# A change to a kernel

A Trainium2 kernel in raw Bass. Each change is traced through the code before it is run; then its result is given, and at the end why.

## The inputs

From the reference program:

~~~python
kernel_name = 'mk_flamingo_gated_d1_seqx_r8_32d50c'
~~~

The reference program's inputs, by name, type and shape:

~~~text
x: float32 [8, 256, 128]
ctx_1024: float32 [8, 256, 128]
g_xattn: float32 [1]
g_ffn: float32 [1]
L0_ffn_Wqkv: float32 [6, 128, 3072]
L0_ffn_q_scale: float32 [6, 64]
L0_ffn_k_scale: float32 [6, 64]
L0_ffn_Wo: float32 [6, 1024, 128]
L0_ffn_ln_g: float32 [6, 128]
L0_ffn_ln_b: float32 [6, 128]
L0_ffn_W1: float32 [6, 128, 682]
L0_ffn_b1: float32 [6, 682]
L0_ffn_W2: float32 [6, 341, 128]
L0_ffn_b2: float32 [6, 128]
~~~

## The kernel

This version passes the check below. Parts that the changes do not touch are left out, as marked.

~~~python
from contextlib import ExitStack
import concourse.bass as bass
from concourse import mybir
F32 = mybir.dt.float32
BF16 = mybir.dt.bfloat16
ALU = mybir.AluOpType
ACT = mybir.ActivationFunctionType
AX_X = mybir.AxisListType.X
P = 128
NB = 8
SEQ = 256
TILES = SEQ // P
D = 128
DEPTH = 6
HEADS = 16
DH = 64
HALF = DH // 2
WIN = 32
NWT = P // WIN
INNER = HEADS * DH
BLK = INNER // P
FF = int(D * 4 * 2 / 3)
FC = [(0, 128), (128, 128), (256, FF - 256)]
ONE = FF - 256
CH = 512
HPC = CH // DH
NBL = NB * DEPTH
EPS = 1e-5
QK_SCALE = 8.0
CHUNKS = [(0, 0), (0, 1), (0, 2), (0, 3), (1, 0), (0, 4), (0, 5), (1, 4), (1, 5), (1, 1), (1, 2), (1, 3)]
ROPES = [c for c in CHUNKS if c[1] < 4]
VALUES = [c for c in CHUNKS if c[1] > 3]
T1S = 12
T2S = 6
BLOCKS = [((0, 2), (1, 3)), ((1, 3), (0, 2))]
SQS = 4
LO, HI = slice(0, D // 2), slice(D // 2, D)
PARTS = [(0, 4), (4, 8), (8, 12), (12, 16)]
def flamingo_kernel(nc, x, ctx, g_xattn, g_ffn, wqkv, q_scale, k_scale, wo, ln_g, ln_b, w1, b1, w2, b2,
                    c_cos, c_sin, c_mask, c_ident, out):
    x_v = x.rearrange("b (t p) d -> p (b t) d", p=P)
    ctx_v = ctx.rearrange("b (t p) d -> p (b t) d", p=P)
    out_v = out.rearrange("b (t p) d -> p (b t) d", p=P)
    with ExitStack() as es:
        def sb(name, shape, dtype=F32):
            return es.enter_context(nc.sbuf_tensor(name, shape, dtype))
        def bank(name, shape):
            return es.enter_context(nc.psum_tensor(name, shape, F32))
        def sem(name):
            return es.enter_context(nc.semaphore(name))
        Wqkv = sb("Wqkv", [P, 2, 3 * INNER])
        Wo = sb("Wo", [P, 2, BLK, D])
        W1 = sb("W1", [P, 2, 2 * FF])
        W2 = sb("W2", [P, 2, len(FC), D])
        B1 = sb("B1", [P, DEPTH, 2, len(FC)])
        G = sb("G", [P, DEPTH])
        Bt = sb("Bt", [P, DEPTH])
        TA = sb("TA", [P, DEPTH, TILES * 2 * DH])
        TB = sb("TB", [P, DEPTH, TILES * 2 * DH])
        mask = sb("mask", [P, TILES, 2 * WIN])
        cosc = sb("cosc", [P, TILES * 2 * DH])
        sinc = sb("sinc", [P, TILES * 2 * DH])
        maskb = sb("maskb", [P, TILES, 2 * WIN], BF16)
        ident = sb("ident", [P, P])
        identb = sb("identb", [P, P], BF16)
        negh = sb("negh", [P, NB * TILES])
        gates = sb("gates", [P, 2])
        tg = sb("tg", [P, 2])
        X1 = sb("X1", [P, NB * TILES, D])
        YF = sb("YF", [P, NB, SEQ + 1])
        SQ = sb("SQ", [P, SQS, CH])
        SSQ = sb("SSQ", [P, TILES, 2, HEADS])
        RC = sb("RC", [P, TILES, 2, HEADS])
        RN = sb("RN", [P, TILES, 2, HEADS])
        T1 = sb("T1", [P, T1S, CH])
        T2 = sb("T2", [P, T2S, CH])
        QT = sb("QT", [P, BLK, SEQ])
        KT = sb("KT", [P, BLK, WIN + SEQ])
        V = sb("V", [P, 3, TILES, INNER])
        PB = sb("PB", [P, TILES, HEADS, 2 * WIN])
        NMX = sb("NMX", [P, TILES, HEADS])
        SS = sb("SS", [P, TILES, HEADS])
        RS = sb("RS", [P, TILES, HEADS])
        PT = sb("PT", [P, TILES, 2, HEADS, WIN])
        PW = sb("PW", [P, TILES, 3, HEADS, WIN])
        OTS = sb("OTS", [P, BLK, SEQ])
        XS = sb("XS", [P, 2, SEQ + 1])
        XN = sb("XN", [P, TILES, D])
        XNT = sb("XNT", [P, SEQ])
        BS = sb("BS", [P, TILES, 6])
        MV = sb("MV", [P, TILES, 2])
        RV = sb("RV", [P, TILES])
        NMR = sb("NMR", [P, TILES])
        G1 = sb("G1", [P, 2, SEQ])
        U = sb("U", [P, len(FC), SEQ])
        pt = PT[:, :, :, :, :].rearrange("p t a i q -> p (t a i q)")
        BSa = pt[:, 0:NB * TILES * 6].rearrange("p (i n) -> p i n", n=6)
        MVa = pt[:, 128:128 + NB * TILES * 2].rearrange("p (i n) -> p i n", n=2)
        RVa = pt[:, 192:192 + NB * TILES]
        CTX = T2[:, 0:4, :].rearrange("p a n -> p (a n)").rearrange("p (k d) -> p k d", d=D)
        Y = V[:, 2, :, :].rearrange("p t n -> p (t n)").rearrange("p (k d) -> p k d", d=D)
        QS = QT[:, 0:3, :].rearrange("p a n -> p (a n)").rearrange("p (l n) -> p l n", l=DEPTH)
        XCT = [OTS[:, 2 * i:2 * i + 2, :].rearrange("p a n -> p (a n)") for i in range(2)]
        Us = [OTS[:, 4 + 2 * i:6 + 2 * i, :].rearrange("p a n -> p (a n)") for i in range(2)]
        Gs = [PB[:, i, 0:HPC, :].rearrange("p h n -> p (h n)") for i in range(2)]
        KB = [bank(f"KB{i}", [P, CH]) for i in range(2)]
        TQ = bank("TQ", [P, 2, CH])
        SP = bank("SP", [P, 2, BLK, 2 * WIN])
        FP = [SP[:, i, :, :].rearrange("p k n -> p (k n)") for i in range(2)]
        M0 = bank("M0", [P, CH])
        M1 = bank("M1", [P, CH])
        HB = [M1, M0, M1]
        x_in = [sem(f"x_in{i}") for i in range(4)]
        ctx_in = [sem(f"ctx_in{i}") for i in range(4)]
        ident_in = sem("ident_in")
        gates_in = sem("gates_in")
        const_in = sem("const_in")
        scale_in = sem("scale_in")
        small_in = sem("small_in")
        ffn_in = sem("ffn_in")
        wqkv_in = sem("wqkv_in")
        w_in = sem("w_in")
        wo_in = sem("wo_in")
        zeroed = sem("zeroed")
        tanh_done = sem("tanh_done")
        tab_done = sem("tab_done")
        f_stats = sem("f_stats")
        f_mv = sem("f_mv")
        f_eps = sem("f_eps")
        f_rv = sem("f_rv")
        f_xn = sem("f_xn")
        f_tr = sem("f_tr")
        f_ev = sem("f_ev")
        f_h = sem("f_h")
        f_gelu = sem("f_gelu")
        f_u = sem("f_u")
        f_o = sem("f_o")
        f_x1 = sem("f_x1")
        bf_done = sem("bf_done")
        xt_mm = sem("xt_mm")
        yf_in = sem("yf_in")
        chunk_mm = sem("chunk_mm")
        v_evac = sem("v_evac")
# ... lines 144 to 182 left out
        y_ready = sem("y_ready")
        out_mm = sem("out_mm")
        o_ready = sem("o_ready")
        out_done = sem("out_done")
        def wide(ap, dim, n):
            shape = list(ap.shape)
            shape[dim] = n
            return ap.broadcast_to(shape)
        def batch(n):
            b = n % NB
            return slice(b * TILES, (b + 1) * TILES)
        def layer(n):
            return n // NB
        def after(eng, s, count):
            if count > 0:
                eng.wait_ge(s, count)
        def quarter(i):
            return slice(4 * i, 4 * i + 4)
        def live(n):
            return 0 <= n < NBL
        def either(eng, *users):
            for n, s, count in users:
                if live(n):
                    eng.wait_ge(s, count)
                    return
        def bank_read(eng, n, i):
            if i < 0:
                n, i = n - 1, i + len(CHUNKS)
            if not live(n):
                return
            if CHUNKS[i] in ROPES:
                eng.wait_ge(rope_done, 8 * n + ROPES.index(CHUNKS[i]) + 1)
            else:
                eng.wait_ge(v_evac, 4 * n + VALUES.index(CHUNKS[i]) + 1)
        block = es.enter_context(nc.Block())
        @block.sync
        def _(sp):
            for i in range(4):
                sp.dma_start(X1[:, quarter(i), :], x_v[:, quarter(i), :]).then_inc(x_in[i], 16)
            sp.dma_start(ident[:, :], c_ident).then_inc(ident_in, 16)
            sp.dma_start(gates[:, 0:1], wide(g_xattn.rearrange("(a n) -> a n", a=1), 0, P)).then_inc(gates_in, 16)
            sp.dma_start(gates[:, 1:2], wide(g_ffn.rearrange("(a n) -> a n", a=1), 0, P)).then_inc(gates_in, 16)
            sp.dma_start(QS[:, :, 0:DH], wide(q_scale.rearrange("(a l) d -> a l d", a=1), 0, P)).then_inc(scale_in, 16)
            sp.dma_start(QS[:, :, DH:2 * DH], wide(k_scale.rearrange("(a l) d -> a l d", a=1), 0, P)
                         ).then_inc(scale_in, 16)
            sp.dma_start(cosc[:, :], c_cos).then_inc(const_in, 16)
            sp.dma_start(sinc[:, :], c_sin).then_inc(const_in, 16)
            sp.dma_start(mask[:, :, :].rearrange("p t n -> p (t n)"), c_mask).then_inc(const_in, 16)
            sp.dma_start(G[:, :], ln_g).then_inc(small_in, 16)
            sp.dma_start(Bt[:, :], ln_b).then_inc(small_in, 16)
            sp.dma_start(B1[:, :, :, :].rearrange("p l h c -> p (l h c)"), b1).then_inc(small_in, 16)
            def load_qkv(l, third):
                cols = slice(third * INNER, (third + 1) * INNER)
                sp.dma_start(Wqkv[:, l % 2, cols], wqkv[l, :, cols]).then_inc(wqkv_in, 16)
            def load_wo(l):
                sp.dma_start(Wo[:, l % 2, :, :], wo[l, :, :].rearrange("(k p) d -> p k d", p=P)).then_inc(wo_in, 16)
            def load_ffn(l):
                sp.dma_start(W1[:, l % 2, :], w1[l, :, :]).then_inc(ffn_in, 16)
                for c, (f0, fn) in enumerate(FC):
                    sp.dma_start(W2[0:fn, l % 2, c, :], w2[l, f0:f0 + fn, :]).then_inc(ffn_in, 16)
                sp.dma_start(W2[ONE:ONE + 1, l % 2, 2, :], b2[l:l + 1, :]).then_inc(ffn_in, 16)
# ... lines 244 to 253 left out
            def place(half, w, v, column):
                sp.dma_start(PW[WIN * v:WIN * v + WIN, :, column, :, :],
                             PT[WIN * w:WIN * w + WIN, :, half, :, :]).then_inc(pw_in, 16)
            def places(m):
                sp.wait_ge(p_turned, 2 * m + 2)
                sp.wait_ge(zeroed, 6)
                after(sp, ot_mm, 2 * m)
                for w in range(NWT):
                    place(1, w, w, w % 2)
                for w in range(1, NWT):
                    place(0, w, w - 1, 1 if w % 2 else 2)
                sp.dma_start(PW[WIN * (NWT - 1):P, 0, 2, :, :], PT[0:WIN, 1, 0, :, :]).then_inc(pw_in, 16)
            for m in range(NBL):
                places(m)
                l = m // NB + 1
                if 2 <= l < DEPTH:
                    if 1 <= m % NB <= 3:
                        sp.wait_ge(wqkv_in, 16 * 3 * l)
# ... lines 272 to 281 left out
            for i, (t0, t1) in enumerate(PARTS):
                sp.wait_ge(o_ready, i + 1)
                sp.dma_start(out_v[:, t0:t1, :], X1[:, t0:t1, :]).then_inc(out_done, 16)
            sp.wait_ge(out_done, 16 * len(PARTS))
        @block.tensor
        def _(pe):
            mm, tr = pe.matmul, pe.transpose
            def turn_in(b):
                if not 0 <= b < NB:
                    return
                pe.wait_ge(f_xn, b + 1)
                if b % 2 == 0:
                    pe.wait_ge(ctx_in[b // 2], 16)
                after(pe, f_ev, b - 1)
                for t in range(TILES):
                    tr(TQ[:, b % 2, t * P:(t + 1) * P], Y[:, b * TILES + t, :], ident[:, :])
                    last = tr(TQ[:, b % 2, SEQ + t * P:SEQ + (t + 1) * P], CTX[:, b * TILES + t, :], ident[:, :])
                last.then_inc(f_tr, 1)
            def hidden(b):
                if not 0 <= b < NB:
                    return
                pe.wait_ge(f_ev, b + 1)
                after(pe, f_u, b - 1)
                for f in range(TILES):
                    last = mm(FP[b % 2][:, f * SEQ:(f + 1) * SEQ], XCT[b % 2][:, SEQ + f * P:SEQ + (f + 1) * P],
                              XCT[b % 2][:, 0:SEQ], start=True, stop=True)
                last.then_inc(f_h, 1)
            def mixed(b):
                if not 0 <= b < NB:
                    return
                pe.wait_ge(f_u, b + 1)
                after(pe, f_x1, b - 1)
                for t in range(TILES):
                    for f in range(TILES):
                        last = mm(KB[b % 2][:, t * D:(t + 1) * D],
                                  Us[b % 2][:, f * SEQ + t * P:f * SEQ + (t + 1) * P], CTX[:, b * TILES + f, :],
                                  start=(f == 0), stop=(f == TILES - 1))
                last.then_inc(f_o, 1)
            def turn_y(b):
                if not 0 <= b < NB:
                    return
                pe.wait_ge(y_ready, b + 1)
                after(pe, yf_in, b - 1)
                for t in range(TILES):
                    last = tr((M0, M1)[b % 2][:, t * P:(t + 1) * P], Y[:, b * TILES + t, :], ident[:, :])
                last.then_inc(xt_mm, 1)
            pe.wait_ge(ident_in, 16)
            for b in range(NB + 3):
                turn_in(b)
                hidden(b - 1)
                mixed(b - 3)
                turn_y(b - 5)
            pe.wait_ge(const_in, 16 * 3)
            pe.wait_ge(f_x1, NB)
            pe.wait_ge(bf_done, 2)
            def step(n):
                turn(n - 2, 7)
                qkv(n - 1, 7)
                sims(n - 2, 1, 1)
                sims(n - 2, 1, 2)
                sims(n - 2, 1, 3)
                qkv(n - 1, 8)
                qkv(n - 1, 9)
                ffn_in_mm(n - 4, 0)
                qkv(n - 1, 10)
                ffn_in_mm(n - 4, 1)
                attend(n - 3, 1, 0)
                qkv(n - 1, 11)
                attend(n - 3, 1, 1)
                ffn_in_mm(n - 4, 2)
                project(n - 3, 0)
                qkv(n, 0)
                project(n - 3, 1)
                turn(n - 1, 0)
                qkv(n, 1)
                turn(n - 1, 1)
                turn(n - 1, 2)
                qkv(n, 2)
                turn_xs(n - 3)
                sims(n - 1, 0, 0)
                turn(n - 1, 3)
                qkv(n, 3)
                turn(n - 1, 4)
                sims(n - 1, 0, 1)
                sims(n - 1, 0, 2)
                sims(n - 1, 0, 3)
                turn(n - 1, 5)
                turn(n - 1, 6)
                qkv(n, 4)
                ffn_out_mm(n - 4)
                turn_xn(n - 3)
                attend(n - 2, 0, 0)
                sims(n - 1, 1, 0)
                attend(n - 2, 0, 1)
                qkv(n, 5)
                qkv(n, 6)
                if n == 0:
                    turn_y(6)
                    turn_y(7)
            def qkv(n, i):
                if not live(n):
                    return
                t, c = CHUNKS[i]
                if i == 0:
                    if n < NB:
                        pe.wait_ge(yf_in, n + 1)
                    else:
                        pe.wait_ge(y_ready, n + 1)
                    pe.wait_ge(wqkv_in, 16 * 3 * (layer(n) + 1))
                bank_read(pe, n, i - 2)
                mm(KB[i % 2][:, :], YF[:, n % NB, t * P:(t + 1) * P], Wqkv[:, layer(n) % 2, c * CH:(c + 1) * CH],
                   start=True, stop=True).then_inc(chunk_mm, 1)
            def tq_free(evacuated, count):
                after(pe, evacuated, min(count, (8 if evacuated is tq_evac else 2) * NBL))
            def turn(m, g):
                if not live(m):
                    return
                pe.wait_ge(qk_ready, 8 * m + g + 1)
                if g == 0:
                    tq_free(ot_evac, 2 * (m - 2) + 2)
                    tq_free(tq_evac, 8 * m + -1)
                elif g == 1:
                    tq_free(ot_evac, 2 * (m - 2) + 2)
                    tq_free(tq_evac, 8 * m + 0)
                elif g == 2:
                    tq_free(tq_evac, 8 * m + 1)
                elif g == 3:
                    tq_free(tq_evac, 8 * m + 2)
                elif g == 4:
                    tq_free(tq_evac, 8 * m + 3)
                elif g == 5:
                    tq_free(tq_evac, 8 * m + 4)
                elif g == 6:
                    tq_free(tq_evac, 8 * m + 5)
                elif g == 7:
                    tq_free(ot_evac, 2 * (m - 1) + 1)
                    tq_free(tq_evac, 8 * m + 6)
                for k in range(4):
                    last = tr(TQ[:, g % 2, k * P:(k + 1) * P],
                              T1[:, (8 * m + g) % T1S, k * P:(k + 1) * P], ident[:, :])
                last.then_inc(tq_mm, 1)
            def sims(m, t, part):
                if not live(m):
                    return
                if part == 0:
                    pe.wait_ge(tq_evac, 8 * m + 4 * t + 3)
                    if m == 0 and t == 0:
                        for a in range(2):
                            mm(SP[:, a, :, :], identb[:, :], wide(maskb[:, t:t + 1, :], 1, BLK), start=True,
                               stop=False, skip_group_check=True)
                    else:
                        pe.wait_ge(masked, 2 * m + t)
                elif part == 2:
                    pe.wait_ge(tq_evac, 8 * m + 4 * t + 4)
                for blk in range(2 * part, 2 * part + 2):
                    for w in range(NWT):
                        for a in range(2):
                            rows = slice(DH * a, DH * a + DH)
                            c = t * P + w * WIN
                            last = mm(SP[WIN * w:WIN * w + WIN, a, blk, :], QT[rows, blk, c:c + WIN],
                                      KT[rows, blk, c:c + 2 * WIN], start=False, stop=True, skip_group_check=True)
                if part == 3:
                    last.then_inc(sims_mm, 1)
            def attend(m, r, phase, part=None):
# ... lines 446 to 459 left out
                for p in range(2) if part is None else (part,):
                    for k in range(2):
                        for b in range(2):
                            block = BLOCKS[phase][b][k]
                            t, rows = block // 2, slice(block % 2 * DH, block % 2 * DH + DH)
                            columns = 3 if block < 3 else 2
                            for a in range(2):
                                blk = 4 * r + 2 * b + p
                                h, i = 2 * blk + a, a * BLK + blk
                                c = p * SEQ + 2 * WIN * block
                                o = TQ[DH * a:DH * a + DH, b, c:c + columns * WIN]
                                last = mm(o.rearrange("p (w q) -> p w q", q=WIN), V[rows, m % 3, t, h * DH:(h + 1) * DH],
                                          PW[rows, t, 0:columns, i, :], start=(phase + p + k == 0), stop=(phase == 1),
                                          skip_group_check=True)
                if part != 0:
                    last.then_inc((at_mm, ot_mm)[phase], 1)
            def project(m, r):
# ... lines 477 to 479 left out
                if r == 0:
                    pe.wait_ge(yf_in, NB)
                    if live(m - 1):
                        pe.wait_ge(u_done, 3 * (m - 1) + 2)
# ... lines 484 to 489 left out
            def turn_xs(q):
                if not live(q):
                    return
                pe.wait_ge(yc_ready, q + 1)
                pe.wait_ge(yf_in, NB)
                if live(q - 1):
                    pe.wait_ge(u_done, 3 * (q - 1) + 3)
                for t in range(TILES):
                    last = tr(M1[:, t * P:(t + 1) * P], XS[:, q % 2, t * P:(t + 1) * P], ident[:, :])
                last.then_inc(xs_mm, 1)
            def turn_xn(q):
                if not live(q):
                    return
                pe.wait_ge(xn_ready, q + 1)
                for t in range(TILES):
                    last = tr(M1[:, t * P:(t + 1) * P], XN[:, t, :], ident[:, :])
                last.then_inc(ft_mm, 1)
            def ffn_in_mm(q, c):
# ... lines 508 to 518 left out
                for half in range(2):
                    last = mm(HB[c][0:fn, half * SEQ:(half + 1) * SEQ],
                              W1[:, layer(q) % 2, half * FF + f0:half * FF + f0 + fn], XNT[:, :],
                              start=True, stop=True)
                last.then_inc(h_mm, 1)
            def ffn_out_mm(q):
                if not live(q):
                    return
                pe.wait_ge(u_done, 3 * q + 3)
                if live(q + 1):
                    pe.wait_ge(yc_ready, q + 1 + 1)
                for k in range(len(FC)):
                    rows = P if k < 2 else ONE + 1
                    last = mm(M0[:, 0:SEQ], W2[0:rows, layer(q) % 2, k, :], U[0:rows, k, :],
                              start=(k == 0), stop=(k == len(FC) - 1))
                last.then_inc(po_mm, 1)
            def turn_out(i):
                pe.wait_ge(y_ready, NBL + 2 * i + 2)
                if i < 2:
                    pe.wait_ge(rope_done, 8 * NBL)
                    pe.wait_ge(v_evac, 4 * NBL)
                else:
                    pe.wait_ge(o_ready, i - 1)
                for k in range(4):
                    b, t = 2 * i + k // 2, k % 2
                    last = tr(KB[i % 2][:, k * P:(k + 1) * P], YF[:, b, t * P:(t + 1) * P], ident[:, :])
                last.then_inc(out_mm, 1)
            for n in range(NBL + 4):
                step(n)
                if n >= NBL + 1:
                    turn_out(n - NBL - 1)
            turn_out(3)
        @block.scalar
        def _(act):
            f = act.activation
            for i in range(4):
                act.dma_start(CTX[:, quarter(i), :], ctx_v[:, quarter(i), :]).then_inc(ctx_in[i], 16)
            for third in range(3):
                cols = slice(third * INNER, (third + 1) * INNER)
                act.dma_start(Wqkv[:, 0, cols], wqkv[0, :, cols]).then_inc(wqkv_in, 16)
            act.wait_ge(gates_in, 16 * 2)
            f(tg[:, :], gates[:, :], ACT.Tanh).then_inc(tanh_done, 1)
            def evac_in(b):
                if not 0 <= b < NB:
                    return
                act.wait_ge(f_tr, b + 1)
                after(act, f_h, b - 1)
                f(XCT[b % 2], TQ[:, b % 2, :], ACT.Copy).then_inc(f_ev, 1)
            def gelu_in(b):
                if not 0 <= b < NB:
                    return
                act.wait_ge(f_h, b + 1)
                after(act, f_u, b - 1)
                f(Gs[b % 2], FP[b % 2], ACT.Gelu).then_inc(f_gelu, 1)
            def evac_in_y(b):
                if not 0 <= b < NB:
                    return
                act.wait_ge(xt_mm, b + 1)
                f(YF[LO, b, 0:SEQ], (M0, M1)[b % 2][LO, 0:SEQ], ACT.Copy)
                f(YF[HI, b, 1:SEQ + 1], (M0, M1)[b % 2][HI, 0:SEQ], ACT.Copy).then_inc(yf_in, 1)
            for b in range(NB + 3):
                evac_in(b)
                gelu_in(b - 1)
                evac_in_y(b - 5)
            act.wait_ge(const_in, 16 * 3)
            f(maskb[:, :, :], mask[:, :, :], ACT.Copy).then_inc(bf_done, 1)
            f(identb[:, :], ident[:, :], ACT.Copy).then_inc(bf_done, 1)
            def step(n):
                square(n - 1, 5)
                exps(n - 2, 1)
                gelu(n - 4, 0)
                square(n - 1, 6)
                gelu(n - 4, 1)
                square(n - 1, 7)
                evac_o(n - 3, 1)
                gelu(n - 4, 2)
                roots(n - 1)
                premask(n - 1, 0)
                square(n, 0)
                evac_turned(n - 1, 0)
                square(n, 1)
                evac_turned(n - 1, 1)
                evac_turned(n - 1, 2)
                square(n, 2)
                evac_turned(n - 1, 3)
                evac_turned(n - 1, 4)
                normalize_xs(n - 3)
                evac_turned(n - 1, 5)
                square(n, 3)
                evac_turned(n - 1, 6)
                square(n, 4)
                premask(n - 1, 1)
                exps(n - 1, 0)
                evac_xn(n - 3)
                evac_o(n - 2, 0)
                evac_v(n, 0)
                evac_v(n, 1)
                evac_turned(n - 1, 7)
                evac_v(n, 2)
                evac_v(n, 3)
                if n == 1:
                    evac_in_y(6)
                    evac_in_y(7)
            def roots(m):
                if not live(m):
                    return
                act.wait_ge(ss_clamped, m + 1)
                act.preload_act_table_set("natural_log_exp_and_others")
                f(RC[:, :, :, :], RC[:, :, :, :], ACT.Ln).then_inc(norms, 1)
                act.wait_ge(norms, m + 1)
                after(act, qk_ready, 8 * m)
                f(RN[:, :, :, :], RC[:, :, :, :], ACT.Exp, scale=-0.5).then_inc(rn_ready, 1)
            def premask(m, t):
                if not live(m) or (m == 0 and t == 0):
                    return
                act.wait_ge(s_shifted, 2 * m + t)
                f(SP[:, :, :, :].rearrange("p a k n -> p (a k) n"), wide(mask[:, t:t + 1, :], 1, HEADS),
                  ACT.Copy).then_inc(masked, 1)
            def normalize_xs(q):
                if not live(q):
                    return
                act.wait_ge(rv_done, q + 1)
                act.wait_ge(nmr_done, q + 1)
                for t in range(TILES):
                    last = f(XN[:, t, :], M1[:, t * P:(t + 1) * P], ACT.Identity, bias=NMR[:, t:t + 1], scale=RV[:, t:t + 1])
                last.then_inc(xn_ready, 1)
            def evac_xn(q):
                if not live(q):
                    return
                act.wait_ge(ft_mm, q + 1)
                act.wait_ge(small_in, 16 * 3)
                f(XNT[:, :], M1[:, 0:SEQ], ACT.Identity, bias=Bt[:, layer(q):layer(q) + 1],
                  scale=G[:, layer(q):layer(q) + 1]).then_inc(xnt_ready, 1)
            def gelu(q, k):
                if not live(q):
                    return
                fn = FC[k][1]
                act.wait_ge(h_mm, 3 * q + k + 1)
                f(G1[0:fn, k % 2, :], HB[k][0:fn, SEQ:2 * SEQ], ACT.Gelu,
                  bias=B1[0:fn, layer(q), 1, k:k + 1]).then_inc(g_ready, 1)
            def evac_o(m, r):
                if not live(m):
                    return
                act.wait_ge(ot_mm, 2 * m + r + 1)
                f(OTS[:, 4 * r:4 * r + 4, :].rearrange("p k n -> p (k n)"),
                  TQ[:, :, :].rearrange("p b n -> p (b n)"), ACT.Copy).then_inc(ot_evac, 1)
            def evac_turned(m, g):
                if not live(m):
                    return
                act.wait_ge(tq_mm, 8 * m + g + 1)
                to, c0 = (QT, g // 4 * P) if g // 2 % 2 == 0 else (KT, WIN + g // 4 * P)
                f(to[:, 4 * (g % 2):4 * (g % 2) + 4, c0:c0 + P],
                  TQ[:, g % 2, :].rearrange("p (k n) -> p k n", k=4), ACT.Copy).then_inc(tq_evac, 1)
            def exps(m, t):
                if not live(m):
                    return
                act.wait_ge(s_shifted, 2 * m + t + 1)
                f(PB[:, t, :, :], PB[:, t, :, :], ACT.Exp).then_inc(p_exp, 1)
            def evac_v(n, i):
                if not live(n):
                    return
                t, c = VALUES[i]
                k = CHUNKS.index((t, c))
                act.wait_ge(chunk_mm, 12 * n + k + 1)
                f(V[:, n % 3, t, (c - 4) * CH:(c - 3) * CH], KB[k % 2][:, :], ACT.Copy).then_inc(v_evac, 1)
            def square(n, i):
                if not live(n):
                    return
                k = CHUNKS.index(ROPES[i])
                act.wait_ge(chunk_mm, 12 * n + k + 1)
                after(act, sq_summed, 8 * n + i + 1 - SQS)
                f(SQ[:, i % SQS, :], KB[k % 2][:, :], ACT.Square).then_inc(sq_done, 1)
            for n in range(NBL + 4):
                step(n)
        @block.vector
        def _(dve):
            tt, ts, stt = dve.tensor_tensor, dve.tensor_scalar, dve.scalar_tensor_tensor
            dve.memset(YF[D // 2:D, :, 0:1], 0.0).then_inc(zeroed, 1)
            dve.memset(XS[D // 2:D, :, 0:1], 0.0).then_inc(zeroed, 1)
            dve.memset(U[P // 2:P, 2, :], 1.0).then_inc(zeroed, 1)
            dve.memset(KT[:, :, 0:WIN], 0.0).then_inc(zeroed, 1)
            def batch_stats(b):
                for i in range(b * TILES, (b + 1) * TILES):
                    last = dve.bn_stats(BSa[:, i, :], X1[:, i, :])
                last.then_inc(f_stats, 1)
            def batch_means(b):
                for i in range(b * TILES, (b + 1) * TILES):
                    last = dve.bn_aggr(MVa[:, i, :], BSa[:, i, :])
                last.then_inc(f_mv, 1)
            def normalize(b, done):
                for i in range(b * TILES, (b + 1) * TILES):
                    last = ts(Y[:, i, :], X1[:, i, :], MVa[:, i, 0:1], RVa[:, i:i + 1], ALU.subtract, ALU.mult)
                last.then_inc(done, 1)
            def quarter_stats(i):
                dve.wait_ge(x_in[i], 16)
                batch_stats(2 * i)
                batch_stats(2 * i + 1)
                dve.wait_ge(f_stats, 2 * i + 2)
                batch_means(2 * i)
                batch_means(2 * i + 1)
            def quarter_in(i):
                dve.wait_ge(f_rv, i + 1)
                normalize(2 * i, f_xn)
                normalize(2 * i + 1, f_xn)
            quarter_stats(0)
            for i in range(4):
                if i < 3:
                    quarter_stats(i + 1)
                quarter_in(i)
            def product(b):
                if not 0 <= b < NB:
                    return
                dve.wait_ge(f_gelu, b + 1)
                after(dve, f_o, b - 1)
                tt(Us[b % 2], FP[b % 2], Gs[b % 2], ALU.mult).then_inc(f_u, 1)
            def residual(b):
                if not 0 <= b < NB:
                    return
                dve.wait_ge(f_o, b + 1)
                stt(out=X1[:, batch(b), :], in0=KB[b % 2][:, 0:TILES * D].rearrange("p (t d) -> p t d", t=TILES),
                    scalar=tg[:, 0:1], in1=X1[:, batch(b), :], op0=ALU.mult, op1=ALU.add).then_inc(f_x1, 1)
                dve.wait_ge(f_x1, b + 1)
                batch_stats(b)
                dve.wait_ge(f_stats, NB + b + 1)
                batch_means(b)
            def normed(b):
                if not 0 <= b < NB:
                    return
                dve.wait_ge(f_rv, 4 + b + 1)
                normalize(b, y_ready)
            dve.wait_ge(tanh_done, 1)
            for b in range(NB + 3):
                product(b)
                residual(b - 2)
                normed(b - 3)
            def step(n):
                inverse_sums(n - 2, 1)
                gated(n - 4, 0)
                squares_sum(n - 1, 6)
                gated(n - 4, 1)
                squares_sum(n - 1, 7)
                rope(n - 1, 6)
                rope(n - 1, 7)
                turned(n - 2, 0)
                turned(n - 2, 1)
                rope(n, 0)
                gated(n - 4, 2)
                add_heads(n - 3)
                rope(n, 1)
                stats(n - 3)
                squares_sum(n, 0)
                rope(n, 2)
                maxima(n - 1, 0)
                shifts(n - 1, 0)
                rope(n, 3)
                rope(n, 4)
                sums(n - 1, 0)
                add_ffn(n - 4)
                inverse_sums(n - 1, 0)
                squares_sum(n, 1)
                squares_sum(n, 2)
                squares_sum(n, 3)
                squares_sum(n, 4)
                maxima(n - 1, 1)
                shifts(n - 1, 1)
                rope(n, 5)
                sums(n - 1, 1)
                squares_sum(n, 5)
            def add_heads(m):
                if not live(m):
                    return
                dve.wait_ge(pj_mm, m + 1)
                tt(XS[LO, m % 2, 0:SEQ], M0[LO, 0:SEQ], YF[LO, m % NB, 0:SEQ], ALU.add)
                tt(XS[HI, m % 2, 1:SEQ + 1], M0[HI, 0:SEQ], YF[HI, m % NB, 1:SEQ + 1], ALU.add).then_inc(yc_ready, 1)
            def turned(m, t):
                if not live(m):
                    return
                dve.wait_ge(p_ready, 2 * m + t + 1)
                after(dve, pw_in, 16 * 8 * m)
                dve.transpose(PT[:, t, :, :, :], PB[:, t, :, :].rearrange("p i (h j) -> p h i j", h=2)
                              ).then_inc(p_turned, 1)
# ... lines 800 to 818 left out
            def squares_sum(n, i):
                if not live(n):
                    return
                t, c = ROPES[i]
                dve.wait_ge(sq_done, 8 * n + i + 1)
                after(dve, ss_clamped, n)
                dve.tensor_reduce(SSQ[:, t, c // 2, (c % 2) * HPC:(c % 2 + 1) * HPC],
                                  SQ[:, i % SQS, :].rearrange("p (k d) -> p k d", k=HPC), AX_X, ALU.add
                                  ).then_inc(sq_summed, 1)
            def stats(q):
                if not live(q):
                    return
                dve.wait_ge(xs_mm, q + 1)
                for t in range(TILES):
                    last = dve.bn_stats(BS[:, t, :], M1[:, t * P:(t + 1) * P])
                last.then_inc(bn_done, 1)
                dve.wait_ge(bn_done, q + 1)
                for t in range(TILES):
                    last = dve.bn_aggr(MV[:, t, :], BS[:, t, :])
                last.then_inc(mv_done, 1)
            def maxima(m, t):
                if not live(m):
                    return
                dve.wait_ge(sims_mm, 2 * m + t + 1)
                dve.tensor_reduce(NMX[:, t, :].rearrange("p (a k) -> p a k", a=2), SP[:, :, :, :], AX_X, ALU.max,
                                  negate=True).then_inc(s_max, 1)
            def shifts(m, t):
                if not live(m):
                    return
                dve.wait_ge(s_max, 2 * m + t + 1)
                after(dve, p_turned, 2 * m + t - 1)
                nmx = NMX[:, t, :].rearrange("p (a k n) -> p a k n", a=2, n=1)
                tt(PB[:, t, :, :].rearrange("p (a k) n -> p a k n", a=2), SP[:, :, :, :], wide(nmx, 3, 2 * WIN),
                   ALU.add).then_inc(s_shifted, 1)
            def sums(m, t):
                if not live(m):
                    return
                dve.wait_ge(p_exp, 2 * m + t + 1)
                dve.tensor_reduce(SS[:, t, :], PB[:, t, :, :], AX_X, ALU.add).then_inc(p_sum, 1)
            def inverse_sums(m, t):
                if not live(m):
                    return
                dve.wait_ge(p_sum, 2 * m + t + 1)
                dve.reciprocal(RS[:, t, :], SS[:, t, :]).then_inc(p_rsum, 1)
            def gated(q, k):
                if not live(q):
                    return
                fn = FC[k][1]
                dve.wait_ge(g_ready, 3 * q + k + 1)
                stt(out=U[0:fn, k, :], in0=HB[k][0:fn, 0:SEQ], scalar=B1[0:fn, layer(q), 0, k:k + 1],
                    in1=G1[0:fn, k % 2, :], op0=ALU.add, op1=ALU.mult).then_inc(u_done, 1)
            def add_ffn(q):
                if not live(q):
                    return
                dve.wait_ge(po_mm, q + 1)
                dve.wait_ge(yc_ready, q + 1)
                c = 1 if layer(q) < DEPTH - 1 else 0
                tt(YF[LO, q % NB, 0:SEQ], M0[LO, 0:SEQ], XS[LO, q % 2, 0:SEQ], ALU.add)
                tt(YF[HI, q % NB, c:c + SEQ], M0[HI, 0:SEQ], XS[HI, q % 2, 1:SEQ + 1], ALU.add).then_inc(y_ready, 1)
            def finish(i):
                t0, t1 = PARTS[i]
                dve.wait_ge(out_mm, i + 1)
                stt(out=X1[:, t0:t1, :], in0=KB[i % 2][:, :].rearrange("p (t d) -> p t d", d=D), scalar=tg[:, 1:2],
                    in1=X1[:, t0:t1, :], op0=ALU.mult, op1=ALU.add).then_inc(o_ready, 1)
            for n in range(NBL + 4):
                step(n)
                if n >= NBL + 1:
                    finish(n - NBL - 1)
            finish(3)
        @block.gpsimd
        def _(pool):
            tt, ts = pool.tensor_tensor, pool.tensor_scalar
            pool.memset(negh[:, :], -0.5).then_inc(zeroed, 1)
            pool.wait_ge(zeroed, 5)
            def power(rv, mv, eps_done, k, done):
                ts(rv, mv, EPS, None, ALU.add).then_inc(eps_done, 1)
                pool.wait_ge(eps_done, k + 1)
                tt(rv, rv, negh[:, 0:rv.shape[1]], ALU.pow).then_inc(done, 1)
            def inverse_in(i):
                pool.wait_ge(f_mv, 2 * i + 2)
                power(RVa[:, quarter(i)], MVa[:, quarter(i), 1], f_eps, i, f_rv)
            def inverse_x1(b):
                pool.wait_ge(f_mv, NB + b + 1)
                power(RVa[:, batch(b)], MVa[:, batch(b), 1], f_eps, 4 + b, f_rv)
            def tables(l):
                qs = QS[:, l, :].rearrange("p (c s d) -> p c s d", c=2, s=2)
                for t in range(TILES):
                    cols = slice(t * 2 * DH, (t + 1) * 2 * DH)
                    tt(TA[:, l, cols], cosc[:, cols], QS[:, l, :], ALU.mult)
                    last = tt(TB[:, l, cols].rearrange("p (c s d) -> p c s d", c=2, s=2),
                              sinc[:, cols].rearrange("p (c s d) -> p c s d", c=2, s=2),
                              qs[:, :, ::-1, :], ALU.mult)
                last.then_inc(tab_done, 1)
            for i in range(4):
                inverse_in(i)
            pool.memset(PW[:, :, :, :, :], 0.0).then_inc(zeroed, 1)
            pool.wait_ge(scale_in, 16 * 2)
            pool.wait_ge(const_in, 16 * 3)
            tables(0)
            for b in range(NB):
                inverse_x1(b)
            for l in range(1, DEPTH):
                tables(l)
            def step(n):
                scale(n - 1, 3)
                scale(n - 1, 4)
                scale(n - 1, 5)
                inverse_deviation(n - 3)
                scale(n - 1, 6)
                add(n - 1, 7)
                add(n, 0)
                scale(n - 1, 7)
                add(n, 1)
                add(n, 2)
                norm(n - 1, 0)
                add(n, 3)
                add(n, 4)
                add(n, 5)
                norm(n - 1, 1)
                clamp(n)
                add(n, 6)
                scale(n, 0)
                scale(n, 1)
                scale(n, 2)
            def inverse_deviation(q):
                if not live(q):
                    return
                pool.wait_ge(mv_done, q + 1)
                ts(NMR[:, :], MV[:, :, 0], -1.0, None, ALU.mult).then_inc(nm_done, 1)
                power(RV[:, :], MV[:, :, 1], var_eps, q, rv_done)
                pool.wait_ge(nm_done, q + 1)
                pool.wait_ge(rv_done, q + 1)
                tt(NMR[:, :], NMR[:, :], RV[:, :], ALU.mult).then_inc(nmr_done, 1)
            def norm(m, t):
                if not live(m):
                    return
                pool.wait_ge(p_rsum, 2 * m + t + 1)
                tt(PB[:, t, :, :], PB[:, t, :, :],
                   wide(RS[:, t, :].rearrange("p (h a) -> p h a", a=1), 2, 2 * WIN), ALU.mult).then_inc(p_ready, 1)
            def clamp(n):
                if not live(n):
                    return
                pool.wait_ge(sq_summed, 8 * n + 8)
                ts(RC[:, :, :, :], SSQ[:, :, :, :], 1e-24, None, ALU.max).then_inc(ss_clamped, 1)
            def add(n, i):
                if not live(n):
                    return
                pool.wait_ge(rope_done, 8 * n + i + 1)
                v = T1[:, (8 * n + i) % T1S, :]
                tt(v, v, T2[:, (8 * n + i) % T2S, :], ALU.add).then_inc(added, 1)
            def scale(m, i):
                if not live(m):
                    return
                t, c = ROPES[i]
                if i == 0:
                    pool.wait_ge(rn_ready, m + 1)
                pool.wait_ge(added, 8 * m + i + 1)
                v = T1[:, (8 * m + i) % T1S, :].rearrange("p (k d) -> p k d", k=HPC)
                r = RN[:, t, c // 2, (c % 2) * HPC:(c % 2 + 1) * HPC]
                tt(v, v, wide(r.rearrange("p (h a) -> p h a", a=1), 2, DH), ALU.mult).then_inc(qk_ready, 1)
            for n in range(NBL + 4):
                step(n)
_INS = ['x', 'ctx_1024', 'g_xattn', 'g_ffn', 'L0_ffn_Wqkv', 'L0_ffn_q_scale', 'L0_ffn_k_scale', 'L0_ffn_Wo',
        'L0_ffn_ln_g', 'L0_ffn_ln_b', 'L0_ffn_W1', 'L0_ffn_b1', 'L0_ffn_W2', 'L0_ffn_b2']
def constants():
    import numpy as np
    f = np.float32
    half = np.arange(0, DH, 2, dtype=f)
    inv_freq = (f(1.0) / f(10000.0) ** (half / f(DH))).astype(f)
    t = np.arange(SEQ, dtype=f)
    freqs = (t[:, None] * inv_freq[None, :]).astype(f)
    base = ((half + f(0.4 * DH)) / f(1.4 * DH)).astype(f)
    power = ((t - SEQ // 2) / f(WIN // 2)).astype(f)
    scale = (base[None, :] ** power[:, None]).astype(f)
    cos, sin = np.cos(freqs).astype(f), np.sin(freqs).astype(f)
    both = np.stack([scale, f(1.0) / scale], 1)
# ... lines 995 to 1000 left out
    def lay(v):
        return np.ascontiguousarray(v.reshape(TILES, P, -1).transpose(1, 0, 2).reshape(P, -1))
# ... lines 1003 to 1005 left out
    m = np.tile(m, (SEQ // WIN, 1)).reshape(SEQ // WIN, WIN, 2 * WIN)
# ... lines 1007 to 1011 left out
def arrays_of(inputs):
    import numpy as np
    a = {name: np.ascontiguousarray(inputs[name]) for name in _INS}
    for name in ('L0_ffn_ln_g', 'L0_ffn_ln_b'):
        a[name] = np.ascontiguousarray(a[name].T)
    b1 = np.zeros((P, DEPTH, 2, len(FC)), a['L0_ffn_b1'].dtype)
    for half in range(2):
        for c, (f0, fn) in enumerate(FC):
            b1[0:fn, :, half, c] = a['L0_ffn_b1'][:, half * FF + f0:half * FF + f0 + fn].T
    a['L0_ffn_b1'] = b1.reshape(P, -1)
    return a | constants()
def kernel(**inputs):
    import concourse.bacc as bacc
    from concourse.bass_utils import run_bass_kernel_spmd
    nc = bacc.Bacc("TRN2", target_bir_lowering=False, num_devices=1)
    arrays = arrays_of(inputs)
    args = [nc.dram_tensor(f"in_{k}", a.shape, mybir.dt.from_np(a.dtype), kind="ExternalInput").ap()
            for k, a in arrays.items()]
    args.append(nc.dram_tensor("out", (NB, SEQ, D), F32, kind="ExternalOutput").ap())
    flamingo_kernel(nc, *args)
    r = run_bass_kernel_spmd(nc, [{f"in_{k}": a for k, a in arrays.items()}], core_ids=[0])
    return r.results[0]["out"]
~~~

## The check

Each version is built for the chip and then run in the instruction-level simulator with its race detector on. The run must end, and the outputs must be finite and agree with the reference within bounds. A version can fail by a data race, a semaphore race, a deadlock, NaN or inf, wrong values, a read of memory that it has not written, or a refusal by the build. The simulator fills memory that was never written with NaN and refuses most reads of bytes that still belong to an earlier tile.

## Change 1, to the kernel above

~~~diff
--- before.py
+++ after.py
@@ -35,6 +35,7 @@
 BLOCKS = [((0, 2), (1, 3)), ((1, 3), (0, 2))]
 SQS = 4
 LO, HI = slice(0, D // 2), slice(D // 2, D)
+WARM = 5
 PARTS = [(0, 4), (4, 8), (8, 12), (12, 16)]
 def flamingo_kernel(nc, x, ctx, g_xattn, g_ffn, wqkv, q_scale, k_scale, wo, ln_g, ln_b, w1, b1, w2, b2,
                     c_cos, c_sin, c_mask, c_ident, out):
@@ -58,6 +59,7 @@
         TA = sb("TA", [P, DEPTH, TILES * 2 * DH])
         TB = sb("TB", [P, DEPTH, TILES * 2 * DH])
         mask = sb("mask", [P, TILES, 2 * WIN])
+        QS = sb("QS", [P, DEPTH, 2 * DH])
         cosc = sb("cosc", [P, TILES * 2 * DH])
         sinc = sb("sinc", [P, TILES * 2 * DH])
         maskb = sb("maskb", [P, TILES, 2 * WIN], BF16)
@@ -99,7 +101,6 @@
         RVa = pt[:, 192:192 + NB * TILES]
         CTX = T2[:, 0:4, :].rearrange("p a n -> p (a n)").rearrange("p (k d) -> p k d", d=D)
         Y = V[:, 2, :, :].rearrange("p t n -> p (t n)").rearrange("p (k d) -> p k d", d=D)
-        QS = QT[:, 0:3, :].rearrange("p a n -> p (a n)").rearrange("p (l n) -> p l n", l=DEPTH)
         XCT = [OTS[:, 2 * i:2 * i + 2, :].rearrange("p a n -> p (a n)") for i in range(2)]
         Us = [OTS[:, 4 + 2 * i:6 + 2 * i, :].rearrange("p a n -> p (a n)") for i in range(2)]
         Gs = [PB[:, i, 0:HPC, :].rearrange("p h n -> p (h n)") for i in range(2)]
@@ -110,6 +111,7 @@
         M0 = bank("M0", [P, CH])
         M1 = bank("M1", [P, CH])
         HB = [M1, M0, M1]
+        MX = [M0, M1]
         x_in = [sem(f"x_in{i}") for i in range(4)]
         ctx_in = [sem(f"ctx_in{i}") for i in range(4)]
         ident_in = sem("ident_in")
@@ -124,6 +126,7 @@
         zeroed = sem("zeroed")
         tanh_done = sem("tanh_done")
         tab_done = sem("tab_done")
+        warm_in = sem("warm_in")
         f_stats = sem("f_stats")
         f_mv = sem("f_mv")
         f_eps = sem("f_eps")
@@ -217,11 +220,10 @@
         block = es.enter_context(nc.Block())
         @block.sync
         def _(sp):
-            for i in range(4):
+            sp.dma_start(X1[:, quarter(0), :], x_v[:, quarter(0), :]).then_inc(x_in[0], 16)
+            sp.dma_start(ident[:, :], c_ident).then_inc(ident_in, 16)
+            for i in range(1, 4):
                 sp.dma_start(X1[:, quarter(i), :], x_v[:, quarter(i), :]).then_inc(x_in[i], 16)
-            sp.dma_start(ident[:, :], c_ident).then_inc(ident_in, 16)
-            sp.dma_start(gates[:, 0:1], wide(g_xattn.rearrange("(a n) -> a n", a=1), 0, P)).then_inc(gates_in, 16)
-            sp.dma_start(gates[:, 1:2], wide(g_ffn.rearrange("(a n) -> a n", a=1), 0, P)).then_inc(gates_in, 16)
             sp.dma_start(QS[:, :, 0:DH], wide(q_scale.rearrange("(a l) d -> a l d", a=1), 0, P)).then_inc(scale_in, 16)
             sp.dma_start(QS[:, :, DH:2 * DH], wide(k_scale.rearrange("(a l) d -> a l d", a=1), 0, P)
                          ).then_inc(scale_in, 16)
@@ -313,7 +315,7 @@
                 after(pe, f_x1, b - 1)
                 for t in range(TILES):
                     for f in range(TILES):
-                        last = mm(KB[b % 2][:, t * D:(t + 1) * D],
+                        last = mm(MX[b % 2][:, SEQ + t * D:SEQ + (t + 1) * D],
                                   Us[b % 2][:, f * SEQ + t * P:f * SEQ + (t + 1) * P], CTX[:, b * TILES + f, :],
                                   start=(f == 0), stop=(f == TILES - 1))
                 last.then_inc(f_o, 1)
@@ -323,17 +325,17 @@
                 pe.wait_ge(y_ready, b + 1)
                 after(pe, yf_in, b - 1)
                 for t in range(TILES):
-                    last = tr((M0, M1)[b % 2][:, t * P:(t + 1) * P], Y[:, b * TILES + t, :], ident[:, :])
+                    last = tr(MX[b % 2][:, t * P:(t + 1) * P], Y[:, b * TILES + t, :], ident[:, :])
                 last.then_inc(xt_mm, 1)
+            pe.wait_ge(warm_in, 1)
+            for _ in range(WARM):
+                mm(KB[0][:, :], T1[:, 0, 0:P], T1[:, 0, :], start=True, stop=True)
             pe.wait_ge(ident_in, 16)
             for b in range(NB + 3):
                 turn_in(b)
                 hidden(b - 1)
                 mixed(b - 3)
                 turn_y(b - 5)
-            pe.wait_ge(const_in, 16 * 3)
-            pe.wait_ge(f_x1, NB)
-            pe.wait_ge(bf_done, 2)
             def step(n):
                 turn(n - 2, 7)
                 qkv(n - 1, 7)
@@ -426,6 +428,7 @@
                 if part == 0:
                     pe.wait_ge(tq_evac, 8 * m + 4 * t + 3)
                     if m == 0 and t == 0:
+                        pe.wait_ge(bf_done, 2)
                         for a in range(2):
                             mm(SP[:, a, :, :], identb[:, :], wide(maskb[:, t:t + 1, :], 1, BLK), start=True,
                                stop=False, skip_group_check=True)
@@ -551,7 +554,10 @@
         @block.scalar
         def _(act):
             f = act.activation
-            for i in range(4):
+            act.dma_start(CTX[:, quarter(0), :], ctx_v[:, quarter(0), :]).then_inc(ctx_in[0], 16)
+            act.dma_start(gates[:, 0:1], wide(g_xattn.rearrange("(a n) -> a n", a=1), 0, P)).then_inc(gates_in, 16)
+            act.dma_start(gates[:, 1:2], wide(g_ffn.rearrange("(a n) -> a n", a=1), 0, P)).then_inc(gates_in, 16)
+            for i in range(1, 4):
                 act.dma_start(CTX[:, quarter(i), :], ctx_v[:, quarter(i), :]).then_inc(ctx_in[i], 16)
             for third in range(3):
                 cols = slice(third * INNER, (third + 1) * INNER)
@@ -574,8 +580,8 @@
                 if not 0 <= b < NB:
                     return
                 act.wait_ge(xt_mm, b + 1)
-                f(YF[LO, b, 0:SEQ], (M0, M1)[b % 2][LO, 0:SEQ], ACT.Copy)
-                f(YF[HI, b, 1:SEQ + 1], (M0, M1)[b % 2][HI, 0:SEQ], ACT.Copy).then_inc(yf_in, 1)
+                f(YF[LO, b, 0:SEQ], MX[b % 2][LO, 0:SEQ], ACT.Copy)
+                f(YF[HI, b, 1:SEQ + 1], MX[b % 2][HI, 0:SEQ], ACT.Copy).then_inc(yf_in, 1)
             for b in range(NB + 3):
                 evac_in(b)
                 gelu_in(b - 1)
@@ -695,6 +701,7 @@
             tt, ts, stt = dve.tensor_tensor, dve.tensor_scalar, dve.scalar_tensor_tensor
             dve.memset(YF[D // 2:D, :, 0:1], 0.0).then_inc(zeroed, 1)
             dve.memset(XS[D // 2:D, :, 0:1], 0.0).then_inc(zeroed, 1)
+            dve.memset(T1[:, 0, :], 0.0).then_inc(warm_in, 1)
             dve.memset(U[P // 2:P, 2, :], 1.0).then_inc(zeroed, 1)
             dve.memset(KT[:, :, 0:WIN], 0.0).then_inc(zeroed, 1)
             def batch_stats(b):
@@ -720,11 +727,6 @@
                 dve.wait_ge(f_rv, i + 1)
                 normalize(2 * i, f_xn)
                 normalize(2 * i + 1, f_xn)
-            quarter_stats(0)
-            for i in range(4):
-                if i < 3:
-                    quarter_stats(i + 1)
-                quarter_in(i)
             def product(b):
                 if not 0 <= b < NB:
                     return
@@ -735,7 +737,7 @@
                 if not 0 <= b < NB:
                     return
                 dve.wait_ge(f_o, b + 1)
-                stt(out=X1[:, batch(b), :], in0=KB[b % 2][:, 0:TILES * D].rearrange("p (t d) -> p t d", t=TILES),
+                stt(out=X1[:, batch(b), :], in0=MX[b % 2][:, SEQ:SEQ + TILES * D].rearrange("p (t d) -> p t d", t=TILES),
                     scalar=tg[:, 0:1], in1=X1[:, batch(b), :], op0=ALU.mult, op1=ALU.add).then_inc(f_x1, 1)
                 dve.wait_ge(f_x1, b + 1)
                 batch_stats(b)
@@ -746,8 +748,18 @@
                     return
                 dve.wait_ge(f_rv, 4 + b + 1)
                 normalize(b, y_ready)
+            quarter_stats(0)
+            quarter_stats(1)
+            quarter_in(0)
+            quarter_stats(2)
+            quarter_in(1)
+            quarter_stats(3)
+            product(0)
+            quarter_in(2)
+            product(1)
+            quarter_in(3)
             dve.wait_ge(tanh_done, 1)
-            for b in range(NB + 3):
+            for b in range(2, NB + 3):
                 product(b)
                 residual(b - 2)
                 normed(b - 3)
@@ -889,7 +901,8 @@
         def _(pool):
             tt, ts = pool.tensor_tensor, pool.tensor_scalar
             pool.memset(negh[:, :], -0.5).then_inc(zeroed, 1)
-            pool.wait_ge(zeroed, 5)
+            pool.memset(PW[:, :, :, :, :], 0.0).then_inc(zeroed, 1)
+            pool.wait_ge(zeroed, 6)
             def power(rv, mv, eps_done, k, done):
                 ts(rv, mv, EPS, None, ALU.add).then_inc(eps_done, 1)
                 pool.wait_ge(eps_done, k + 1)
@@ -911,14 +924,11 @@
                 last.then_inc(tab_done, 1)
             for i in range(4):
                 inverse_in(i)
-            pool.memset(PW[:, :, :, :, :], 0.0).then_inc(zeroed, 1)
             pool.wait_ge(scale_in, 16 * 2)
             pool.wait_ge(const_in, 16 * 3)
             tables(0)
             for b in range(NB):
                 inverse_x1(b)
-            for l in range(1, DEPTH):
-                tables(l)
             def step(n):
                 scale(n - 1, 3)
                 scale(n - 1, 4)
@@ -940,6 +950,8 @@
                 scale(n, 0)
                 scale(n, 1)
                 scale(n, 2)
+                if n % NB == 2 and n // NB + 1 < DEPTH:
+                    tables(n // NB + 1)
             def inverse_deviation(q):
                 if not live(q):
                     return
~~~

### Trace

1. The diff in order.
 - `WARM = 5`.
 - `QS` becomes its own SBUF tensor. Its alias on `QT[:, 0:3]` goes.
 - `MX = [M0, M1]`.
 - New semaphore `warm_in`.
 - SP loads `x` quarter 0, then `ident`, then quarters 1 to 3. The gates loads move to the ACT queue.
 - `mixed` writes `MX[b % 2]` columns 256:512 instead of `KB[b % 2]` columns 0:256. `residual` reads there.
 - `turn_y` and `evac_in_y` keep M0/M1 columns 0:256, now under the name `MX`.
 - PE runs five matmuls from `T1[:, 0]` into `KB[0]`.
 - The PE waits on `const_in`, `f_x1 >= 8` and `bf_done` go. `bf_done` moves into `sims(0, 0, 0)`.
 - DVE zeroes `T1[:, 0]`. Its input order changes, with `product(0)` and `product(1)` pulled forward.
 - Pool zeroes `PW` early and waits for `zeroed >= 6`. `tables(1..5)` move into steps 2, 10, 18, 26 and 34.

2. Space. In bytes per partition:
 - The weights `Wqkv` 24576, `Wo` 8192, `W1` 5456, `W2` 3072, and `B1`/`G`/`Bt` 192 give 41488.
 - `TA`/`TB` 12288, `mask` 512, `cosc`/`sinc` 2048, `maskb` 256, `ident` 512, `identb` 256, `negh`/`gates`/`tg` 80 give 57440.
 - `X1` 8192, `YF` 8224, `SQ` 8192, `SSQ`/`RC`/`RN` 768, `T1` 24576, `T2` 12288 give 119680.
 - `QT` 8192, `KT` 9216, `V` 24576, `PB` 8192, `NMX`/`SS`/`RS` 384, `PT` 8192, `PW` 12288, `OTS` 8192 give 198912.
 - `XS` 2056, `XN` 1024, `XNT` 1024, the small statistics 80, `G1` 2048, `U` 3072 give 208216.
 - `QS` adds 6·128·4 = 3072, for a total of 211288. The Trainium skill's SBUF page gives about 208 KiB usable. About 1,500 bytes remain, enough for small padding.

3. Warm-up. Are its operands written? `dve.memset(T1[:, 0, :], 0.0).then_inc(warm_in, 1)` precedes `pe.wait_ge(warm_in, 1)`. The stationary operand is [128,128] and the moving one [128,512], with one full-bank output. All are legal. Could `rope(0, 0)` overwrite T1 slot 0 under these reads? DVE first waits for `f_o >= 8`, raised by a later PE matmul, and matmuls complete in program order. `KB[0]` is next written by PE itself in `qkv(0, 0)`. Closed.

4. `zeroed`. DVE gives 4 (`YF`, `XS`, `U`, `KT`), pool gives 2 (`negh`, `PW`). The total is 6, and pool issues both of its own before waiting. `places` also waits for 6. `warm_in` is separate. There is no ambiguity and no hang.

5. The DVE reorder. Does `product(0)` before `quarter_in(2)` deadlock? `product(0)` needs `f_gelu` 1, hence `hidden(0)`, which PE reaches after `turn_in(1)`, needing `f_xn` 2 from `quarter_in(0)`. `product(1)` needs `hidden(1)` after `turn_in(2)`, needing `f_xn` 3 from `quarter_in(1)`. Both are already issued. The loop then starts at 2. `residual(0)` still follows the `tanh_done` wait.

6. `QS` and the tables. `tables(1)` runs at the end of pool step 2, and layer 1 starts at n = 8. At n = 42 the test 5 + 1 < 6 is false, so layers 1 to 5 occur once each. `QS` is no longer overwritten by `evac_turned`. The `tab_done` wait lies in the partly omitted `rope`, so its count is not seen.

7. The dropped PE waits. `identb` and `maskb` are first read in `sims(0, 0, 0)`, after the moved `bf_done` wait. The SP banks were last read by `product(7)`, and `mixed(7)` waits for `f_u >= 8`. `KB` no longer carries residual data, so `qkv(0, 0)` needs only `yf_in >= 1` and the weights. The T2 bytes under `CTX` are overwritten by DVE only after `residual(7)`. These close.

8. The shared banks. PE iteration i runs `mixed(i - 3)` and then `turn_y(i - 5)`. The indices have one parity, so both use one bank: columns 256:512 and columns 0:256. Is `turn_y` held until DVE has read the upper half? At i = 5, `mixed(2)` fills M0 upper and raises `f_o` to 3. `turn_y(0)` waits only for `y_ready >= 1`, and its `after(pe, yf_in, -1)` emits nothing. On DVE, `y_ready` 1 comes from `normed(0)` in loop trip 3, while `residual(2)`, which reads M0 upper, runs in trip 4. So `y_ready` 1 always precedes that read and cannot order the transpose after it.

9. Middle and last trips. At i = 6, `turn_y(1)` waits for `y_ready` 2 (trip 4), yet `residual(3)` reads M1 in trip 5. At i = 9, `turn_y(4)` waits for `y_ready` 5 (trip 7) and `yf_in >= 3`, while `residual(6)` reads M0 in trip 8. At i = 10 the pair is `turn_y(5)` and `residual(7)` on M1. No other wait stands between the two PE calls. The `turn_y(6)` of `step(0)` is ordered, since `normed(6)` follows `residual(7)` in trip 9.

10. The opposite direction: can `mixed(k)` write upper columns while ACT still reads the lower ones of `turn_y(k - 4)`? For k = 4, `hidden(6)` waits for `f_ev >= 7`, raised by `evac_in(6)` in ACT trip 6, after `evac_in_y(0)` in trip 5. That is held. For k = 6, no `hidden(8)` exists. `f_u >= 7` depends on `gelu_in(6)`, which precedes `evac_in_y(2)` in ACT trip 7, and the nearest `yf_in` wait is 2, while 3 is needed. So `mixed(6)` against `evac_in_y(2)` on M0 is unordered, and `mixed(7)` against `evac_in_y(3)` on M1 likewise.

11. Do disjoint columns excuse this? The Trainium skill's PSUM page says two engines on one bank and quadrant collide even at different addresses, a TensorE write against a VectorE or ScalarE read included, and that guarding must be by bank. All accesses here span all four quadrants or a pair of them, so no quadrant split separates them. In the earlier version, `mixed` used KB and `turn_y` used M0/M1, so the pairs never shared a bank.

12. Weighing. Space, liveness, initialisation and values hold in the printed lines. The remaining fault is bank sharing, first met at `turn_y(0)` against `residual(2)` on M0, then at every trip to i = 10, with the ACT pairs at the end. The missing order is certain. Actual overlap depends on timing, since `product(4)` sits between `normed(0)` and `residual(2)`, which leaves some chance that a time-based check stays quiet. The forecast is a data race in the form of a PSUM bank conflict.

Verdict before the run: it fails with a data race (chance of passing: 36 in 100).

### Result

The version failed with a data race.

~~~text
PsumBankConflict: PSUM bank conflict (core 0): PE WRITE(M0) and the earlier DVE READ(M0) both use PSUM bank 6, partitions 0-31, and nothing orders them: the earlier instruction is DVE instruction #71 and engine PE is only synchronized with DVE instructions through #69.
Prior Instruction I-20156 : DVE TensorScalarPtr wait:S[f_o]>=3 out=[dt.float32@X1_set+512:[[2048, 128], [1, 256]]] in=[dt.float32@M0_set+256:[[512, 128], [1, 256]], dt.float32@tg_set:[[2, 128], [1, 1]], dt.float32@X1_set+512:[[2048, 128], [1, 256]]] op0=AluOpType.mult reverse0=False op1=AluOpType.add reverse1=False apply_transpose=False is_tensor_scalar_addr=False is_scalar_tensor_tensor=True is_tensor_tensor_scan=False negate_second_output=False  update:S[f_x1]++1
Current Instruction I-776 :  PE Matmult wait:S[y_ready]>=1 out=[dt.float32@M0_set:[[512, 128], [1, 128]]] in=[dt.float32@ident_set:[[128, 128], [1, 128]], dt.float32@V_set+4096:[[6144, 128], [1, 128]]] start_tensor_calc=True stop_tensor_calc=True is_transpose=True tile_size=(128, 128) tile_position=(0, 0) 
~~~

## Trying a fix

Step 8 found it: DVE #71, waiting `f_o` >= 3, is `residual(2)` reading `M0`; PE I-776, waiting `y_ready` >= 1, is `turn_y(0)`. `turn_y` must wait for `residual(b + 2)`. Step 10's slip needs `mixed(b)` to wait for `evac_in_y(b - 4)`.

~~~diff
--- before.py
+++ after.py
@@ -314,4 +314,5 @@
                 pe.wait_ge(f_u, b + 1)
                 after(pe, f_x1, b - 1)
+                after(pe, yf_in, b - 3)
                 for t in range(TILES):
                     for f in range(TILES):
@@ -325,4 +326,5 @@
                 pe.wait_ge(y_ready, b + 1)
                 after(pe, yf_in, b - 1)
+                pe.wait_ge(f_x1, min(b + 3, NB))
                 for t in range(TILES):
                     last = tr(MX[b % 2][:, t * P:(t + 1) * P], Y[:, b * TILES + t, :], ident[:, :])
~~~

The two waits order both halves of each shared bank, and through them the ACT read against the DVE read. Neither closes a cycle: `mixed(b + 2)` is issued before `turn_y(b)`, and `turn_y(b - 4)` two iterations before `mixed(b)`. The counts stay within 8. The risk left is a fault behind the first one, above all the unseen `tab_done` count, which could hang now that `tables` is spread over the steps. Chance of passing: 84 in 100.

The patched version passed the check.

The run confirms that both PE waits together leave no bank conflict and no hang; neither was run alone, and the patched version was not run on a chip. It cures the fault and keeps the shared banks, giving up the overlap of `turn_y(b)` with the read of `residual(b + 2)`. Raising the `y_ready` count to `min(b + 2, NB)` in `turn_y` would order it too, though after `normed(b + 1)`. The suspected `tab_done` hang did not appear.

## Why change 1 failed

The deciding rule is stated by the message and by the Trainium skill's PSUM page: guard by bank and quadrant, since disjoint columns still collide. Before the change `mixed` used KB and `turn_y` used M0/M1, so no bank was shared.

A chip can be harmed too: by that page an overlap raises `PSUM_COLLISION` and mostly gives the reader wrong data. Whether the two overlap on silicon is not run.

The trace in hindsight. Step 8 decided it, naming the very pair of the message. The result settles step 12's doubt whether `product(4)` would keep the check quiet: it did not. The later DVE pairs of step 9 and the ACT pairs of step 10 recount as unordered in the failing version, but the message shows none of them. In the patched version they still share banks, and the two waits order them. Step 6 left the `tab_done` wait in `rope` unseen; the passing run shows that the spread tables did not hang it. The build got past step 2's roughly 1,500 spare bytes.

To carry over. When a matmul output moves into the unused columns of a PSUM bank, check trip by trip that any two accesses to the same bank and quadrant by different engines, reads included, are ordered one way or the other, whatever columns they touch. A wait on an earlier batch's result orders an access after a read only if that result itself comes after the read.
